# A change to a kernel

A Trainium2 kernel in raw Bass. Each change is traced through the code before it is run; then its result is given, and at the end why.

## The inputs

From the reference program:

~~~python
kernel_name = 'mk_seq_preln_d2_jaxref_r8_2044e9'
~~~

The reference program's inputs, by name, type and shape:

~~~text
L0_attn_hidden_states: float32 [8, 256, 128]
L0_attn_W_qkv: float32 [2048, 128]
L0_attn_conv_w: float32 [2048, 1, 4]
L0_attn_W_z: float32 [1024, 128]
L0_attn_W_b: float32 [16, 128]
L0_attn_W_a: float32 [16, 128]
L0_attn_dt_bias: float32 [16]
L0_attn_A_log: float32 [16]
L0_attn_norm_weight: float32 [64]
L0_attn_W_out: float32 [128, 1024]
L0_ffn_gate_w: float32 [8, 128]
L0_ffn_gate_b: float32 [8]
L0_ffn_w1: float32 [8, 128, 176]
L0_ffn_b1: float32 [8, 176]
L0_ffn_w3: float32 [8, 128, 176]
L0_ffn_b3: float32 [8, 176]
L0_ffn_w2: float32 [8, 176, 128]
L0_ffn_b2: float32 [8, 128]
L0_ffn_sw1: float32 [128, 176]
L0_ffn_sb1: float32 [176]
L0_ffn_sw3: float32 [128, 176]
L0_ffn_sb3: float32 [176]
L0_ffn_sw2: float32 [176, 128]
L0_ffn_sb2: float32 [128]
L1_attn_ln1_g: float32 [128]
L1_attn_ln1_b: float32 [128]
L1_attn_ln2_g: float32 [128]
L1_attn_ln2_b: float32 [128]
L1_attn_Wqkv: float32 [128, 384]
L1_attn_Wo: float32 [128, 128]
L1_attn_W1: float32 [128, 512]
L1_attn_b1: float32 [512]
L1_attn_W2: float32 [512, 128]
L1_attn_b2: float32 [128]
L1_ffn_shared_up: float32 [1, 128, 512]
L1_ffn_shared_down: float32 [1, 512, 128]
L1_ffn_routed_up: float32 [8, 128, 512]
L1_ffn_routed_down: float32 [8, 512, 128]
L1_ffn_router_w: float32 [128, 8]
~~~

## The kernel

This version passes the check below. Parts that the changes do not touch are left out, as marked.

~~~python
from contextlib import ExitStack
import numpy as np
import concourse.bass as bass
from concourse import mybir
F32 = mybir.dt.float32
BF16 = mybir.dt.bfloat16
ALU = mybir.AluOpType
ACT = mybir.ActivationFunctionType
X_AXIS = mybir.AxisListType.X
XY_AXIS = mybir.AxisListType.XY
P = 128
SEQS, SEQ = 8, 256
CH = SEQ // P
PAIRS, G = SEQS // 2, 2 * CH
KH, VH, DH = 8, 16, 64
QK_TILES, V_TILES = 4, 8
MIX = 2 * QK_TILES + V_TILES
NP = MIX // 2
TAPS = 4
BATCH = 4
NB = VH // BATCH
BLOCK = 32
QUADS = P // BLOCK
HEADS = CH * VH
# ... lines 25 to 29 left out
AG = 4
# ... lines 31 to 55 left out
MERGE64 = (7, 5, 6, 7)
# ... lines 57 to 63 stand in the diff
UP_ORDER = (*range(E, E + 4), *range(E), E + 4, E + 5)
# ... lines 65 to 80 left out
        for q, scale in enumerate((AD ** -0.5, 1.0)):
# ... lines 82 to 97 left out
def program(nc, t, out):
    with ExitStack() as ctx:
# ... lines 100 to 105 left out
        ident_bf = sb("ident_bf", [P, P], BF16)
        causal_bf = sb("causal_bf", [P, AG, P], BF16)
# ... lines 108 to 152 left out
        tt = carve(1, [HEADS, 2 * BLOCK])
# ... lines 154 to 199 left out
        hzT = w_eps[:, :, :].rearrange("p (m a) d -> p m (a d)", a=2)
# ... lines 201 to 232 left out
        act_pad = sb("act_pad", [P, 1])
# ... lines 234 to 240 left out
        ps = ctx.enter_context(nc.psum_tensor("ps", [P, 8, 512], F32))
        names = (
            "consts_in small_in w_ba_in w_mix_in w_z_in w_out_in tiles_cleared w_b_in w_c_in w_d_in m_down_in w2r_cleared setup_pool setup_dve setup_act "
            "alog_split "
            "act_step dve_step first_step inv_step dve_step2 pool_step2 "
            "x_loaded ln_loaded x_updated x1_stored d_ln_var d_ln_rstd d_h_ready d_hT_psum d_hT_ready "
# ... lines 247 to 253 stand in the diff
            "lg_psum shift_ready rexp_done rw_ready rwT_psum rwT_ready "
# ... lines 255 to 261 left out
        def after(engine, name, count):
            if count > 0:
                engine.wait_ge(s[name], count)
# ... lines 265 to 270 left out
        def up_bank(p, k):
# ... lines 272 to 277 stand in the diff
            return ap.unsqueeze(2).to_broadcast([ap.shape[0], ap.shape[1], n])
# ... lines 279 to 291 left out
        def _(sp):
# ... lines 293 to 299 left out
            for it in range(-2, SEQS):
# ... lines 301 to 308 left out
                if has_i:
                    sp.wait_ge(s["x_updated"], CH * (it + 1))
# ... lines 311 to 313 left out
                if it + 2 == SEQS - 1:
                    sp.wait_ge(s["mix_psum"], NP * SEQS)
                    sp.dma_start(w1, t["w1"]).then_inc(s["w1_in"], 16)
                if it + 1 == SEQS - 1:
                    sp.wait_ge(s["b64_psum"], 4 * SEQS)
                    sp.wait_ge(s["um_blocks"], QUADS * SEQS)
# ... lines 320 to 328 left out
            for it in range(PAIRS):
                if it + 1 < PAIRS:
                    sp.wait_ge(s["merged"], G * it + G)
# ... lines 332 to 339 left out
        def _(pool):
            pool.memset(half_power[:, :], -0.5)
            pool.memset(act_pad[:, :], 0.0).then_inc(s["act_step"], 1)
            pool.memset(rw[:, :, E:E + 1], 1.0)
            pool.memset(pool_pad[:, 0:1], 0.0).then_inc(s["setup_pool"], 1)
            def cleared_tiles():
                pool.memset(um[:, :, :], 0.0).then_inc(s["tiles_cleared"], 1)
                pool.memset(tt[:, :, :], 0.0).then_inc(s["tiles_cleared"], 1)
# ... lines 348 to 382 left out
            def weighted(i, b):
                pool.wait_ge(s["e_ready"], 4 * i + b // 2 + 1)
                hs = slice(BATCH * b, BATCH * (b + 1))
# ... lines 386 to 395 left out
            def unit_blocks(n, q):
                pool.wait_ge(s["uc_ready"], n + 1)
                after(pool, "e_psum", 4 * n)
                r = slice(BLOCK * q, BLOCK * (q + 1))
                pool.tensor_scalar(um[r, :, r], uc[r, :, :], -1.0, None, ALU.mult).then_inc(s["um_blocks"], 1)
# ... lines 401 to 405 left out
            for it in range(-2, SEQS):
                has_i, has_n, has_f = stages(it)
                i, n, f = it, it + 1, it + 2
# ... lines 409 to 421 stand in the diff
                    root_of_squares(i, 0)
# ... lines 423 to 426 left out
                if has_n:
# ... lines 428 to 430 left out
                    pool.wait_ge(s["um_blocks"], QUADS * n + 1)
                    unit_blocks(n, 3)
                    pool.wait_ge(s["um_blocks"], QUADS * n + 2)
# ... lines 434 to 440 left out
                if has_n:
                    unit_blocks(n, 0)
                    pool.wait_ge(s["um_blocks"], QUADS * n + 3)
                    unit_blocks(n, 1)
                    pool.wait_ge(s["um_blocks"], QUADS * n + 4)
                if has_f:
# ... lines 447 to 452 stand in the diff
            def pair_layers(it, more):
# ... lines 454 to 471 left out
        def _(act):
# ... lines 473 to 480 left out
                act.dma_start(ln_gb[:, j:j + 1], t[name].rearrange("(d a) -> d a", a=1)).then_inc(s["w_c_in"], 16)
# ... lines 482 to 487 stand in the diff
            def turned_norm(f):
                act.wait_ge(s["d_hT_psum"], f + 1)
                after(act, "z_psum", 4 * (f - 2))
                act.activation(hT3[:, f % 3, :], ps[:, 2, 0:SEQ], ACT.Copy).then_inc(s["d_hT_ready"], 1)
            def exponentials(f):
                act.wait_ge(s["exp_in_ready"], f + 1)
                after(act, "logdec_ready", f)
                act.activation(exp_out[:, :, :], exp_in[:, :, :], ACT.Exp).then_inc(s["exp_done"], 1)
# ... lines 496 to 512 left out
            def seed(f, p):
                act.wait_ge(s["mix_psum"], NP * f + p + 1)
# ... lines 515 to 518 left out
                for j in range(2):
                    m = 2 * p + j
                    act.activation(conv_tile(f, m), ps[:, PAIR_BANK[p], j * SEQ:(j + 1) * SEQ], ACT.Copy,
                                   scale=conv_w[:, m, TAPS - 1:TAPS]).then_inc(s["seeded"], 1)
            def silu(f, p):
                act.wait_ge(s["conv_done"], NP * f + p + 1)
# ... lines 525 to 528 left out
                act.activation(both, both, ACT.Silu).then_inc(s["qk_silu" if p < QK_TILES else "v_silu"], 1)
            def v_tokens(n, c, j):
                act.wait_ge(s["vtok_psum"], 4 * n + 2 * c + j + 1)
                after(act, "e_psum", 4 * (n - 1) + 2 * (c + 1))
                act.activation(v_tok[:, c, 8 * j:8 * (j + 1), :], ps[:, V_BANKS[j], :].rearrange("p (a b) -> p a b", b=DH),
                               ACT.Copy).then_inc(s["vtok_ready"], 1)
# ... lines 535 to 539 left out
            def diagonal_blocks(n, c):
                hs = slice(VH * c, VH * (c + 1))
                after(act, "b32_psum", 2 * n)
                after(act, "um_blocks", QUADS * n)
                for lo, hi in ((0, NB),) if c == 0 else ((0, NB - 1), (NB - 1, NB)):
                    act.wait_ge(s["at_ready"], CH * NB * n + NB * c + hi)
                    for q in range(QUADS):
                        r = slice(BLOCK * q, BLOCK * (q + 1))
                        act.activation(atc[r, hs, :].rearrange("p (g y) n -> p g y n", g=2)[:, :, 2 * lo:2 * hi, :],
                                       at[r, hs, r].rearrange("p (g y) n -> p g y n", g=2)[:, :, 2 * lo:2 * hi, :], ACT.Copy)\
                            .then_inc(s["atc_ready"], 1)
            def solved32(n, c):
                act.wait_ge(s["a32_psum"], 2 * n + c + 1)
                after(act, "b32_psum", 2 * n)
                act.wait_ge(s["sum_psum"], CH * NB * (n + 1))
                act.activation(xs32[:, VH * c:VH * (c + 1), :], ps[:, LEVEL32[c], :].rearrange("p (h d) -> p h d", d=BLOCK), ACT.Copy)\
                    .then_inc(s["x32_ready"], 1)
            def second_block(n):
                act.wait_ge(s["tt_ready"], n + 1)
                act.activation(tt[BLOCK:2 * BLOCK, :, BLOCK:2 * BLOCK], tt[BLOCK:2 * BLOCK, :, 0:BLOCK], ACT.Copy)\
                    .then_inc(s["t2_ready"], 1)
            def merged32(n, c):
                hs = slice(VH * c, VH * (c + 1))
                act.wait_ge(s["b32_psum"], 2 * n + c + 1)
# ... lines 564 to 570 stand in the diff
                hs = slice(VH * c + 8 * g, VH * c + 8 * (g + 1))
                act.wait_ge(s["a64_psum"], 4 * n + 2 * c + g + 1)
                after(act, "b64_psum", 4 * n)
                act.activation(xs64[64:128, hs, :], ps[64:128, LEVEL64[2 * c + g], :].rearrange("p (h d) -> p h d", d=DH), ACT.Copy)\
                    .then_inc(s["x64_ready"], 1)
            def merged64(n, c, g):
                hs = slice(VH * c + 8 * g, VH * c + 8 * (g + 1))
                act.wait_ge(s["b64_psum"], 4 * n + 2 * c + g + 1)
                act.activation(um[0:64, hs, 64:128], ps[0:64, MERGE64[2 * c + g], :].rearrange("p (h d) -> p h d", d=DH), ACT.Copy)\
                    .then_inc(s["u64_ready"], 1)
            def solutions(i, c):
# ... lines 582 to 586 left out
                for g in range(2):
                    act.wait_ge(s["e_psum"], 4 * i + 2 * c + g + 1)
                    act.activation(eps[:, 8 * g:8 * (g + 1), :], ps[:, 5 + g, :].rearrange("p (a b) -> p a b", b=DH), ACT.Copy)\
                        .then_inc(s["e_ready"], 1)
            def gate(i, c, j):
                act.wait_ge(s["z_psum"], 4 * i + 2 * c + j + 1)
                after(act, "hzT_psum", 4 * (i - 1) + 2 * c)
                act.activation(hz_slot(i, c)[:, 8 * j:8 * (j + 1), :],
                               ps[:, (7, 5)[j], :].rearrange("p (a b) -> p a b", b=DH), ACT.Silu)\
                    .then_inc(s["z_done"], 1)
            def end_state(i):
                act.wait_ge(s["s_psum"], i + 1)
                after(act, "qs_psum", 2 * i)
                act.activation(state[:, :, :], ps[:, 6, :].rearrange("p (a b) -> p a b", b=P), ACT.Copy)\
                    .then_inc(s["s_ready"], 1)
            def squares(i, c):
                act.wait_ge(s["hz_ready"], 4 * i + 2 * (c + 1))
                after(act, "o_var", CH * i + c)
# ... lines 605 to 615 stand in the diff
                act.activation(hT0, ps[:, FIRST_TURN[i > 0], :], ACT.Copy).then_inc(s["hT_ready"], 1)
# ... lines 617 to 624 left out
            def router(p, k):
                act.wait_ge(s["shift_ready"], p * N_RT + k + 1)
                act.activation(rexp[:, :, :], logit[:, :, :], ACT.Exp).then_inc(s["rexp_done"], 1)
            for it in range(-2, SEQS):
                has_i, has_n, has_f = stages(it)
                i, n, f = it, it + 1, it + 2
                if has_f:
# ... lines 632 to 639 stand in the diff
                    exponentials_of_a()
# ... lines 641 to 648 stand in the diff
                if has_n:
# ... lines 650 to 654 left out
                if has_n:
                    diagonal_blocks(n, 1)
                    for p in range(QK_TILES, NP):
# ... lines 658 to 683 left out
                if has_f:
                    seed(f, 0)
                    seed(f, 1)
# ... lines 687 to 692 stand in the diff
                    gate_of_tile(0, 8)
                if has_i:
                    turned_heads(i, 0, 1)
# ... lines 696 to 701 left out
                if has_n:
                    for c in range(CH):
                        for j in range(2):
# ... lines 705 to 713 stand in the diff
                    solved64(n, 0, 1)
# ... lines 715 to 751 left out
            turned_heads(SEQS - 1, 1, 0)
            hidden_tiles_of(0, 11)
            gate_of_tile(0, 12)
# ... lines 755 to 761 stand in the diff
                    src = ps[:, 7, :]
                    if gb is None:
                        act.activation(hT_m, src, ACT.Copy).then_inc(s["hT_ready"], 1)
                    else:
                        act.activation(hT, src, ACT.Identity, bias=ln_gb[:, 2 * gb + 1:2 * gb + 2],
                                       scale=ln_gb[:, 2 * gb:2 * gb + 1]).then_inc(s["hT_ready"], 1)
                def load_table(function):
                    act.wait_ge(s["act_step"], tables[0])
                    act.activation(act_pad[:, :], act_pad[:, :], function).then_inc(s["act_step"], 1)
                    tables[0] += 1
                def hidden(p, e, banks, half):
                    q = EXPERTS * p + e
                    for i in range(HT1):
                        act.wait_ge(s["mup_psum"], HT1 * q + i + 1)
                        act.activation(hid1[half][:, i, :], ps[:, banks[i], :], ACT.Gelu).then_inc(s["mgelu"], 1)
# ... lines 777 to 802 left out
                def probabilities(u):
                    if u >= 2:
                        act.wait_ge(s["av_psum"], it * UNITS + u - 1)
                    for j in range(4):
                        act.wait_ge(s["st_psum"], (it * UNITS + u) * 4 + j + 1)
                        act.activation(probsT[u % 2][:, j, :], ps[:, 4 + j, :], ACT.Exp).then_inc(s["probs_ready"], 1)
# ... lines 809 to 819 left out
                act.activation(a_outT, ps[:, 4, :], ACT.Copy).then_inc(s["aoT_ready"], 1)
# ... lines 821 to 839 left out
        def _(pe):
            pe.wait_ge(s["consts_in"], 16)
# ... lines 842 to 847 stand in the diff
                for c in range(CH):
# ... lines 849 to 858 left out
            def chunk_ends(n, f, has_f):
# ... lines 860 to 862 left out
                after(pe, "conv_done", NP * (n + 1))
# ... lines 864 to 867 left out
            def gate(i, n, c, j, has_i):
                if n == 0:
                    pe.wait_ge(s["w_z_in"], 16)
                if c == 1:
# ... lines 872 to 877 stand in the diff
                if p >= 5:
                    pe.wait_ge(s["conv_done"], NP * f + p - 1)
                elif not has_n:
                    pe.wait_ge(s["exp_in_ready"], f + 1)
                    pe.wait_ge(s["w_mix_in"], 16)
                elif p < 2:
                    pe.wait_ge(s["dm_ready"], CH * NB * n + p + 7)
                elif p == 2:
# ... lines 886 to 893 left out
            def decay_sums(n, k):
                if k < 2:
                    pe.wait_ge(s["conv_done"], NP * n + k + 1)
# ... lines 897 to 900 left out
                pe.matmul(ps[:, k % 2, :].rearrange("p (h n) -> p h n", h=BATCH), causal_bf[:, 0, :],
                          over_heads(ident_bf[:, :], BATCH), start=True, stop=False, skip_group_check=True)
# ... lines 903 to 905 left out
            def key_products(n, k):
# ... lines 907 to 912 stand in the diff
                    after(pe, "u64_ready", 4 * n)
                else:
                    pe.wait_ge(s["pt_ready"], CH * NB * n + k - 1)
                for g in range(2):
                    r = DH * g
                    mm = pe.matmul(ps[:, KK_BANKS[k % 2][g], 0:2 * P].rearrange("p (q n) -> p q n", q=2),
                                   mix_qk[n % 2][r:r + DH, QK_TILES + b, cs], mix_qk[n % 2][r:r + DH, b::QK_TILES, cs],
                                   start=True, stop=True)
# ... lines 921 to 930 stand in the diff
                    pe.wait_ge(s["ktok_ready"], n + 1)
# ... lines 932 to 936 left out
            def k_tokens(n):
                pe.wait_ge(s["vtok_ready"], 4 * n + 1)
                for m in range(QK_TILES):
                    mm = pe.transpose(ps[:, 2, m * P:(m + 1) * P], mix_qk[n % 2][:, QK_TILES + m, 0:P], ident)
# ... lines 941 to 946 stand in the diff
                pe.wait_ge(s["z_done"], 4 * n + 3 + c)
                for h in range(VH):
                    v = VH * c + h
                    o = slice(BLOCK * h, BLOCK * (h + 1))
                    pe.matmul(ps[32:64, LEVEL32[c], o], at[0:32, v, 32:64], tt[0:32, v, 0:32], start=True, stop=True)
                    mm = pe.matmul(ps[96:128, LEVEL32[c], o], at[64:96, v, 96:128], tt[64:96, v, 0:32], start=True, stop=True)
                mm.then_inc(s["a32_psum"], 1)
            def merge32(n, c):
                if c == 0:
                    pe.wait_ge(s["uc_ready"], n + 1)
                pe.wait_ge(s["x32_ready"], 2 * n + c + 1)
# ... lines 958 to 963 left out
                mm.then_inc(s["b32_psum"], 1)
            def solve_head64(n, c, g, h):
                v = VH * c + 8 * g + h
                return pe.matmul(ps[64:128, LEVEL64[2 * c + g], DH * h:DH * (h + 1)], at[0:64, v, 64:128], tt[0:64, v, :],
# ... lines 968 to 971 left out
                                 start=True, stop=True)
# ... lines 973 to 979 stand in the diff
            def solve_and_merge64(n, g):
                pe.wait_ge(s["u32_ready"], 2 * n + 2)
                pe.wait_ge(s["um_blocks"], QUADS * n + 2)
                pe.wait_ge(s["x64_ready"], 4 * n + 2 + g)
# ... lines 984 to 986 left out
                solving.then_inc(s["a64_psum"], 1)
                merging.then_inc(s["b64_psum"], 1)
            def merge64(n, g):
                pe.wait_ge(s["x64_ready"], 4 * n + 4)
                if g == 1:
                    pe.wait_ge(s["u64_ready"], 4 * n + 1)
# ... lines 993 to 995 left out
            def solve(i, c, g):
                if c == 0 and g == 0:
                    pe.wait_ge(s["u64_ready"], 4 * (i + 1))
                    pe.wait_ge(s["um_blocks"], QUADS * (i + 1))
# ... lines 1000 to 1002 left out
                if c == 1:
                    pe.wait_ge(s["r_ready"], 2 * (i + 1))
# ... lines 1005 to 1009 left out
                                   start=True, stop=True)
                mm.then_inc(s["e_psum"], 1)
            def outputs(i, c, g):
                pe.wait_ge(s["e_ready"], 4 * i + 2 * c + g + 1)
                if c == 0 and g == 0:
                    after(pe, "x_updated", CH * i)
                if c == 1 and g == 0:
                    pe.wait_ge(s["qs_done"], 2 * i + 2)
                for h in range(8):
                    v = 8 * g + h
# ... lines 1020 to 1022 left out
            def end_state(i):
                pe.wait_ge(s["ktok_ready"], i + 1)
                pe.wait_ge(s["we_ready"], NB * (i + 1))
                for m in range(QK_TILES):
                    for k in (m, m + QK_TILES):
                        r = DH * (k // QK_TILES)
                        mm = pe.matmul(ps[r:r + DH, 6, m * P:(m + 1) * P], k_tok[:, m, r:r + DH],
                                       w_eps[:, 2 * k:2 * k + 2, :].rearrange("p a b -> p (a b)"), start=True, stop=True)
                mm.then_inc(s["s_psum"], 1)
# ... lines 1032 to 1037 stand in the diff
                        mm = pe.matmul(ps[:, banks[g], m * P:(m + 1) * P], mix_qk[i % 2][r:r + DH, first + m, P:2 * P],
                                       state[r:r + DH, m, :], start=True, stop=True)
                        if m == QK_TILES - 1:
                            mm.then_inc(s[done], 1)
            def turn_heads(i, c, j):
                if j == 0:
# ... lines 1044 to 1070 stand in the diff
            def turn_first(i):
# ... lines 1072 to 1077 left out
            def route_first(p):
# ... lines 1079 to 1086 stand in the diff
                mm.then_inc(s["lg_psum"], 1)
            def up_tile(p, k):
                if p == 0 and k >= 2:
                    pe.wait_ge(s["prod_ready"], k - 1)
                elif p > 0 and k >= 3:
# ... lines 1092 to 1098 left out
            for it in range(-2, SEQS):
# ... lines 1100 to 1103 left out
                if has_n:
# ... lines 1105 to 1117 stand in the diff
                    decay_sums(n, 5)
# ... lines 1119 to 1121 left out
                    key_products(n, 5)
# ... lines 1123 to 1130 stand in the diff
                    solve(i, 0, 0)
# ... lines 1132 to 1144 left out
                if has_i:
                    pe.wait_ge(s["s_ready"], i + 1)
# ... lines 1147 to 1167 left out
                if has_i:
# ... lines 1169 to 1174 stand in the diff
                    up_tile(0, 8)
                if has_i:
                    turn_heads(i, 0, 1)
                if it == SEQS - 1:
                    up_tile(0, 9)
                if has_i:
                    project_out(i, n, 0, has_n)
# ... lines 1182 to 1198 left out
                if it == SEQS - 2:
                    pe.wait_ge(s["w1_in"], 16)
# ... lines 1201 to 1235 left out
            def pair_layers(it, more):
# ... lines 1237 to 1242 left out
                def route(src, w):
                    for c in range(G):
                        mm = pe.matmul(ps[:, 6, E * c:E * (c + 1)], src[:, c * P:(c + 1) * P], w, start=True, stop=True)
                    mm.then_inc(s["lg_psum"], 1)
# ... lines 1247 to 1250 left out
                else:
                    pe.wait_ge(s["x_updated"], CH * SEQS)
# ... lines 1253 to 1257 left out
                for c in range(G):
                    cs = slice(c * P, (c + 1) * P)
                    if c == 3:
                        pe.wait_ge(s["merged"], it * G + 1)
# ... lines 1262 to 1270 left out
                    if c >= 2:
                        pe.wait_ge(s["merged"], it * G + c - 1)
# ... lines 1273 to 1285 left out
                def down(p, e, bank, half, chunks=range(G)):
# ... lines 1287 to 1290 left out
                    for c in chunks:
                        for i in range(HT1):
                            mm = pe.matmul(ps[:, bank, c * P:(c + 1) * P], hid1[half][:, i, c * P:(c + 1) * P],
# ... lines 1294 to 1296 left out
                if it > 0:
                    pe.wait_ge(s["merged"], it * G + 2)
# ... lines 1299 to 1304 stand in the diff
                    pe.matmul(ps[:, c, 0:3 * P], hT[:, c * P:(c + 1) * P], a_wqkv, start=True, stop=True)\
# ... lines 1306 to 1436 left out
                mm.then_inc(s["wo_psum"], 1)
# ... lines 1438 to 1443 stand in the diff
                        .then_inc(s["fup_psum"], 1)
# ... lines 1445 to 1451 left out
                pe.wait_ge(s["m_down_in"], 16 * 2)
# ... lines 1453 to 1458 stand in the diff
                here = FIRST_LATE if more else EXPERTS
# ... lines 1460 to 1468 left out
        def _(dve):
            dve.wait_ge(s["setup_pool"], 1)
            def constants_of_masks():
                dve.wait_ge(s["consts_in"], 16)
                dve.tensor_copy(ident_bf[:, :], ident).then_inc(s["setup_dve"], 1)
                dve.tensor_copy(causal_bf[:, :, :], over_heads(con[:, C_CAUSAL:C_CAUSAL + P], AG)).then_inc(s["setup_dve"], 1)
# ... lines 1475 to 1491 left out
            def norm_after(me, src, dst, chunks, prefix, count):
                dve.wait_ge(s[prefix + "ln_rstd"], count)
# ... lines 1494 to 1506 left out
            def convolve(me, f, p):
# ... lines 1508 to 1518 left out
                ins.then_inc(s["conv_done"], 1)
# ... lines 1520 to 1578 left out
            def steps_of_inverse(me, n, first, last):
                if first == 0:
                    dve.wait_ge(s["atc_ready"], 3 * QUADS * (n + 1))
                    assert me.n == 0
                    me.did(dve.transpose(inv, atc[:, :, :].rearrange("p b i -> p i b")))
                for j in range(max(first, 1), last):
                    rows = BLOCK - 1 - j
                    tmp = inv_tmp[:, 0:rows * j].rearrange("p (i c) -> p i c", c=j)
                    me.settle()
                    me.did(dve.tensor_tensor(tmp, inv[:, j + 1:BLOCK, j:j + 1].to_broadcast([P, rows, j]),
                                             inv[:, j:j + 1, 0:j].to_broadcast([P, rows, j]), ALU.mult))
                    me.settle()
                    me.did(dve.tensor_tensor(inv[:, j + 1:BLOCK, 0:j], inv[:, j + 1:BLOCK, 0:j], tmp, ALU.subtract))
# ... lines 1592 to 1604 left out
            def gated(me, i, c, g):
                hs = slice(8 * g, 8 * (g + 1))
                if g == 0:
                    dve.wait_ge(s["z_done"], 4 * i + 2 * (c + 1))
                dve.wait_ge(s["o_psum"], 4 * i + 2 * c + g + 1)
                o = halves((7, 5)[g])
                if c == 1:
                    me.did(dve.tensor_tensor(qstate[:, hs, :], o, qstate[:, hs, :], ALU.add))
                    me.settle()
                    o = qstate[:, hs, :]
                dve.scalar_tensor_tensor(hz_slot(i, c)[:, hs, :], o, DH ** -0.5, hz_slot(i, c)[:, hs, :], ALU.mult, ALU.mult)\
                    .then_inc(s["hz_ready"], 1)
            def sum_squares(me, i, c):
                dve.wait_ge(s["hz_sq"], CH * i + c + 1)
                after(dve, "o_rstd_ready", CH * i + c)
                me.did(dve.tensor_reduce(ssq[:, :], squared(i), X_AXIS, ALU.add))
                me.settle()
                dve.tensor_scalar(ssq[:, :], ssq[:, :], 1.0 / DH, 1e-6, ALU.mult, ALU.add).then_inc(s["o_var"], 1)
            def residual(i, c):
# ... lines 1624 to 1626 left out
                dve.wait_ge(s["y_psum"], CH * i + c + 1)
                dve.tensor_tensor(x_res[:, c, :], ps[:, 6 + c, 0:P], x_in[:, c, :], ALU.add)\
                    .then_inc(s["x_updated"], 1)
            def take_state(me, i):
                for g in range(2):
                    hs = slice(8 * g, 8 * (g + 1))
                    dve.wait_ge(s["ks_psum"], 2 * i + g + 1)
                    if g == 0:
                        dve.wait_ge(s["gam_ready"], i + 1)
                    me.did(dve.tensor_tensor(kstate[:, hs, :], halves((7, 5)[g]), g16(i, hs), ALU.mult))
                    me.settle()
                    dve.tensor_tensor(v_tok[:, 1, hs, :], v_tok[:, 1, hs, :], kstate[:, hs, :], ALU.subtract)\
                        .then_inc(s["r_ready"], 1)
            def query_state(me, i):
                for g in range(2):
                    hs = slice(8 * g, 8 * (g + 1))
                    dve.wait_ge(s["qs_psum"], 2 * i + g + 1)
                    dve.tensor_tensor(qstate[:, hs, :], halves((6, 7)[g]), g16(i, hs), ALU.mult)\
                        .then_inc(s["qs_done"], 1)
# ... lines 1646 to 1651 left out
            def route(me, it, k, with_bias):
                dve.wait_ge(s["lg_psum"], it * N_RT + k + 1)
                lg = ps[:, FIRST_LOGITS[it > 0] if k == 0 else 6, 0:G * E].rearrange("p (c e) -> p c e", c=G)
                me.did(dve.tensor_reduce(rmax[:, :], lg, X_AXIS, ALU.max))
                me.settle()
                dve.tensor_tensor(logit[:, :, :], lg, over_last(rmax[:, :], E), ALU.subtract)\
                    .then_inc(s["shift_ready"], 1)
                dve.wait_ge(s["rexp_done"], it * N_RT + k + 1)
                me.did(dve.tensor_reduce(rsum[:, :], rexp[:, :, :], X_AXIS, ALU.add))
                me.settle()
                me.did(dve.reciprocal(rsum[:, :], rsum[:, :]))
                me.settle()
                me.did(dve.tensor_tensor(score[:, :, :], rexp[:, :, :], over_last(rsum[:, :], E), ALU.mult))
                me.settle()
                chosen = score
                if with_bias:
                    me.did(dve.tensor_tensor(biased[:, :, :], score[:, :, :], over_heads(gate_b[:, :], G), ALU.add))
                    me.settle()
                    chosen = biased
                dve.memset(pad[:, :], 0.0)
                for c in range(G):
                    me.did(dve.max(top[:, c, :], chosen[:, c, :]))
                me.settle()
                second = top[:, :, 1:2].to_broadcast([P, G, E])
                me.did(dve.tensor_tensor(over2[:, :, :], chosen[:, :, :], second, ALU.is_gt))
                me.did(dve.tensor_tensor(is2[:, :, :], chosen[:, :, :], second, ALU.is_equal))
                me.settle()
                me.did(dve.tensor_tensor_scan(rank[:, :, :].rearrange("p c e -> p (c e)"), reset,
                                              is2[:, :, :].rearrange("p c e -> p (c e)"), 0.0, ALU.mult, ALU.add))
                me.did(dve.tensor_reduce(room[:, :], over2[:, :, :], X_AXIS, ALU.add))
                me.settle()
                me.did(dve.tensor_scalar(room[:, :], room[:, :], -1.0, 2.0, ALU.mult, ALU.add))
                me.settle()
                me.did(dve.tensor_tensor(rank[:, :, :], rank[:, :, :], over_last(room[:, :], E), ALU.is_le))
                me.settle()
                me.did(dve.tensor_tensor(is2[:, :, :], is2[:, :, :], rank[:, :, :], ALU.mult))
                me.settle()
                me.did(dve.tensor_tensor(is2[:, :, :], is2[:, :, :], over2[:, :, :], ALU.add))
                me.settle()
                chosen_weights = rw[:, :, 0:E] if k == 0 else gates[:, :, :]
                dve.tensor_tensor(chosen_weights, score[:, :, :], is2[:, :, :], ALU.mult).then_inc(s["rw_ready"], 1)
            def product_of_tile(p, k):
                dve.wait_ge(s["gate_done"], p * UP0 + k + 1)
                if k % 2 == 0 and k >= (4 if p > 0 else 2):
                    dve.wait_ge(s["hid_ready"], p * UP0 // 2 + k // 2 - (1 if p > 0 else 0))
                dve.scalar_tensor_tensor(prod[prod_of(p, k)][:, k % 2, :], ps[:, up_bank(p, k), :],
                                         b1[:, UP_ORDER[k]:UP_ORDER[k] + 1], gate3[k % 3], ALU.add, ALU.mult)\
                    .then_inc(s["prod_ready"], 1)
            me = Steps(dve, s["first_step"], 0, 0)
            for it in range(-2, SEQS):
                has_i, has_n, has_f = stages(it)
                i, n, f = it, it + 1, it + 2
                lanes = Steps(dve, s["inv_step"], n, INV_STEPS)
# ... lines 1705 to 1730 left out
                if has_n:
                    products(me, n, 6)
# ... lines 1733 to 1772 stand in the diff
                    steps_of_inverse(lanes, n, 27, BLOCK - 1)
                    turned_inverse(lanes, n)
                if it == SEQS - 1:
                    product_of_tile(0, 9)
                if has_i:
                    residual(i, 0)
                if it == SEQS - 1:
                    product_of_tile(0, 10)
                    product_of_tile(0, 11)
# ... lines 1782 to 1798 left out
            def pair_layers(it, more):
# ... lines 1800 to 1826 left out
                for half in range(2):
# ... lines 1828 to 1831 left out
                    for e in range(E):
                        for c in chunks:
# ... lines 1834 to 1838 left out
                            else:
                                ins.then_inc(s["merged"], 1)
                    k = 2 * half + 1
                    dve.wait_ge(s["merged"], it * G + CH * (half + 1))
# ... lines 1843 to 1977 left out
~~~

## The check

Each version is built for the chip and then run in the instruction-level simulator with its race detector on. The run must end, and the outputs must be finite and agree with the reference within bounds. A version can fail by a data race, a semaphore race, a deadlock, NaN or inf, wrong values, a read of memory that it has not written, or a refusal by the build. The simulator fills memory that was never written with NaN and refuses most reads of bytes that still belong to an earlier tile.

## Change 1, to the kernel above

~~~diff
--- before.py
+++ after.py
@@ -57,7 +57,6 @@
 INV_STEPS = 2 * BLOCK - 2
 PAIR_BANK = (0, 1, 3, 4, 2, 4, 2, 4)
 KK_BANKS = ((3, 4), (5, 6))
-HT_BANKS = (6, 7)
 V_BANKS = (2, 4)
 BA_AT = 256
 FIRST_TURN, FIRST_LOGITS = (0, 7), (2, 6)
@@ -247,7 +246,7 @@
             "ba_psum exp_in_ready exp_done logdec_ready mix_psum seeded "
             "conv_done qk_silu v_silu z_psum z_done gam_psum gam_ready "
             "ktok_psum ktok_ready vtok_psum vtok_ready gm_ready sum_psum dm_ready kk_psum at_ready pt_ready "
-            "w1_in atc_ready t2_ready tt_ready uc_ready um_blocks a32_psum x32_ready b32_psum u32_ready a64_psum x64_ready "
+            "w1_in atc_ready t2_ready tt_ready uc_ready um_blocks a32_psum x32_ready b32_psum u32_ready tt32_ready a64_psum x64_ready "
             "b64_psum u64_ready e_psum e_ready we_ready s_psum s_ready o_psum hz_ready hz_sq o_var o_rstd_ready "
             "merged hn_ready ks_psum r_ready qs_psum qs_done hzT_psum hzT_ready y_psum "
             "pair_loaded ln_var ln_rstd norm_scaled h_ready hT_psum hT_ready "
@@ -272,6 +271,8 @@
             return 2 * (k % 3) if p > 0 else 3 * (k % 2)
         def prod_of(p, k):
             return (k // 2) % 2 if p > 0 else 0
+        def ht_bank(i, c):
+            return 7 if c == 1 and i == SEQS - 1 else 6
         def over_heads(ap, n):
             return ap.unsqueeze(1).to_broadcast([ap.shape[0], n, ap.shape[1]])
         def over_last(ap, n):
@@ -409,13 +410,12 @@
                 if has_f:
                     inverse_root_of_norm(f)
                 if it == -2:
-                    cleared_tiles()
                     pool.wait_ge(s["consts_in"], 16)
                 if has_n:
                     for k in range(5, CH * NB):
                         masked_decays(n, k)
                 if has_i:
-                    after(pool, "y_psum", CH * i)
+                    after(pool, "y_psum", CH * i - 1)
                     for b in range(NB):
                         weighted(i, b)
                 if has_i:
@@ -447,6 +447,7 @@
                     for k in range(2, NB + 1):
                         masked_decays(f, k)
                 if it == -2:
+                    cleared_tiles()
                     scaled_w_out()
                     weights_of_experts()
             me = Steps(pool, s["pool_step2"], 0, 0)
@@ -482,6 +483,8 @@
             act.dma_start(a_b2[:, :], t["a_b2"].partition_broadcast(P)).then_inc(s["w_c_in"], 16)
             act.dma_start(m_rt[:, :], t["router_w"]).then_inc(s["w_d_in"], 16)
             act.wait_ge(s["setup_pool"], 1)
+            act.wait_ge(s["act_step"], 1)
+            act.activation(act_pad[:, :], act_pad[:, :], ACT.Exp).then_inc(s["act_step"], 1)
             def exponentials_of_a():
                 act.wait_ge(s["alog_split"], 2)
                 act.activation(exp_a[:, :, :], exp_a[:, :, :], ACT.Exp).then_inc(s["setup_act"], 1)
@@ -564,7 +567,7 @@
                 after(act, "e_psum", 4 * n)
                 src = ps[:, LEVEL32[c], :].rearrange("p (h d) -> p h d", d=BLOCK)
                 act.wait_ge(s["t2_ready"], n + 1)
-                act.activation(tt[32:64, hs, 0:32], src[32:64], ACT.Copy)
+                act.activation(tt[32:64, hs, 0:32], src[32:64], ACT.Copy).then_inc(s["tt32_ready"], 1)
                 act.activation(um[64:96, hs, 96:128], src[64:96], ACT.Copy, scale=-1.0)
                 act.activation(um[0:32, hs, 32:64], src[0:32], ACT.Copy, scale=-1.0).then_inc(s["u32_ready"], 1)
             def solved64(n, c, g):
@@ -605,11 +608,9 @@
                 act.activation(squared(i), hz_slot(i, c), ACT.Square).then_inc(s["hz_sq"], 1)
             def turned_heads(i, c, j):
                 act.wait_ge(s["hzT_psum"], 4 * i + 2 * c + j + 1)
-                if c == 0:
-                    act.wait_ge(s["r_ready"], 2 * (i + 1))
-                else:
-                    act.wait_ge(s["y_psum"], CH * i + 1)
-                act.activation(hzT[:, 4 * j:4 * (j + 1), :], ps[:, HT_BANKS[c], :].rearrange("p (a b) -> p a b", b=P),
+                act.wait_ge(s["r_ready"], 2 * (min(i + c, SEQS - 1) + 1))
+                after(act, "y_psum", CH * i + c)
+                act.activation(hzT[:, 4 * j:4 * (j + 1), :], ps[:, ht_bank(i, c), :].rearrange("p (a b) -> p a b", b=P),
                                ACT.Copy).then_inc(s["hzT_ready"], 1)
             def turned_first(i):
                 act.wait_ge(s["hT_psum"], i * N_HT + 1)
@@ -632,8 +633,6 @@
                     turned_norm(f)
                 if has_n:
                     decay_matrix(n, 3)
-                if has_i and i > 0:
-                    turned_heads(i - 1, 1, 0)
                 if has_f:
                     exponentials(f)
                 if it == -2:
@@ -641,8 +640,6 @@
                     act.wait_ge(s["small_in"], 16 * 6)
                 if has_n:
                     decay_matrix(n, 4)
-                if has_i and i > 0:
-                    turned_heads(i - 1, 1, 1)
                 if it == SEQS - 1:
                     hidden_tiles_of(0, 3)
                     gate_of_tile(0, 4)
@@ -687,6 +684,9 @@
                     seed(f, 2)
                     seed(f, 3)
                     seed(f, 4)
+                if has_i and i > 0:
+                    turned_heads(i - 1, 1, 0)
+                    turned_heads(i - 1, 1, 1)
                 if has_i:
                     turned_heads(i, 0, 0)
                 if it == SEQS - 1:
@@ -705,9 +705,9 @@
                             gate(n, c, j)
                     if n == 0:
                         act.wait_ge(s["tiles_cleared"], 2)
+                    second_block(n)
                     solved32(n, 0)
                     solved32(n, 1)
-                    second_block(n)
                     merged32(n, 0)
                     merged32(n, 1)
                     solved64(n, 0, 0)
@@ -755,7 +755,7 @@
             turned_heads(SEQS - 1, 1, 1)
             gate_of_tile(0, 13)
             hidden_tiles_of(0, 13)
-            tables = [1]
+            tables = [2]
             def pair_layers(it, more):
                 def transpose_out(k, gb=None):
                     act.wait_ge(s["hT_psum"], it * N_HT + k + 1)
@@ -842,6 +842,10 @@
             for bank in LEVEL32:
                 for h in range(BATCH):
                     pe.transpose(ps[:, bank, h * P:(h + 1) * P], ident, ident)
+            def keep_busy(bank, count):
+                for _ in range(count):
+                    pe.matmul(ps[:, bank, :].rearrange("p (h n) -> p h n", h=AG), ident_bf[:, :], causal_bf[:, :, :],
+                              start=True, stop=True)
             def turn_norm(f):
                 pe.wait_ge(s["d_h_ready"], f + 1)
                 after(pe, "conv_done", NP * f - 1)
@@ -872,6 +876,8 @@
                     pe.wait_ge(s["z_done"], 4 * n + j + 1)
                 elif has_i:
                     pe.wait_ge(s["hz_ready"], 4 * i + 3 + j)
+                    if j == 0:
+                        after(pe, "x_updated", CH * i)
                 pe.matmul(ps[:, (7, 5)[j], :], hT3[:, n % 3, c * P:(c + 1) * P], w_z[:, 512 * j:512 * (j + 1)],
                           start=True, stop=True).then_inc(s["z_psum"], 1)
             def project(f, p, n, has_n):
@@ -907,6 +913,8 @@
                 c, b = k // NB, k % NB
                 cs = slice(c * P, (c + 1) * P)
                 if k == 0:
+                    pe.wait_ge(s["conv_done"], NP * n + 7)
+                    keep_busy(2, 7)
                     pe.wait_ge(s["qk_silu"], QK_TILES * (n + 1))
                     pe.wait_ge(s["conv_done"], NP * (n + 1))
                 elif k == 1:
@@ -921,10 +929,11 @@
                 mm.then_inc(s["kk_psum"], 1)
             def v_tokens(n, f, c, j, has_f):
                 if c == 0 and j == 0:
-                    pe.wait_ge(s["v_silu"], (NP - QK_TILES) * (n + 1))
                     pe.wait_ge(s["gam_ready"], n + 1)
                     if has_f:
                         pe.wait_ge(s["exp_in_ready"], f + 1)
+                    keep_busy(2, 6)
+                    pe.wait_ge(s["v_silu"], (NP - QK_TILES) * (n + 1))
                 elif c == 0:
                     pe.wait_ge(s["pt_ready"], CH * NB * (n + 1))
                 elif j == 0:
@@ -941,6 +950,8 @@
                 mm.then_inc(s["ktok_psum"], 1)
             def solve32(i, n, c, has_i):
                 if c == 0:
+                    pe.wait_ge(s["z_done"], 4 * n + 3)
+                    keep_busy(7, 10)
                     pe.wait_ge(s["tt_ready"], n + 1)
                     if n == 0:
                         pe.wait_ge(s["tiles_cleared"], 2)
@@ -973,7 +984,9 @@
             def solve64(i, n, g, has_i):
                 if g == 0 and has_i:
                     pe.wait_ge(s["x_updated"], CH * i + 1)
-                pe.wait_ge(s["u32_ready"], 2 * n + 1)
+                pe.wait_ge(s["tt32_ready"], 2 * n + 1)
+                if g == 1:
+                    pe.wait_ge(s["u32_ready"], 2 * n + 1)
                 for h in range(8):
                     mm = solve_head64(n, 0, g, h)
                 mm.then_inc(s["a64_psum"], 1)
@@ -1032,6 +1045,8 @@
             def from_state(i, first, banks, frees, done):
                 for free, count in frees:
                     pe.wait_ge(s[free], count)
+                    if free == "s_ready":
+                        keep_busy(banks[0], 5)
                 for m in range(QK_TILES):
                     for g in range(2):
                         r = DH * g
@@ -1044,27 +1059,26 @@
                     pe.wait_ge(s["hn_ready"], CH * i + c + 1)
                 if c == 0 and j == 0:
                     pe.wait_ge(s["e_ready"], 4 * (i + 1))
+                    after(pe, "hzT_ready", 4 * i)
                 elif c == 0:
                     pe.wait_ge(s["hzT_ready"], 4 * i + 1)
-                elif j == 0:
+                elif j == 1:
+                    pe.wait_ge(s["hzT_ready"], 4 * i + 3)
+                elif i + 1 < SEQS:
+                    pe.wait_ge(s["e_ready"], 4 * (i + 2))
+                else:
                     pe.wait_ge(s["hz_ready"], 4 * (i + 1))
-                    if i + 1 < SEQS:
-                        pe.wait_ge(s["u64_ready"], 4 * (i + 2))
-                else:
-                    pe.wait_ge(s["hzT_ready"], 4 * i + 3)
                 for m in range(4):
                     at_m = 8 * j + 2 * m
-                    mm = pe.transpose(ps[:, HT_BANKS[c], m * P:(m + 1) * P],
+                    mm = pe.transpose(ps[:, ht_bank(i, c), m * P:(m + 1) * P],
                                       hz_slot(i, c)[:, at_m:at_m + 2, :].rearrange("p a b -> p (a b)"), ident)
                 mm.then_inc(s["hzT_psum"], 1)
             def project_out(i, n, c, has_n):
                 pe.wait_ge(s["hzT_ready"], 4 * i + 2 * (c + 1))
                 if i == 0 and c == 0:
                     pe.wait_ge(s["norm_scaled"], 1)
-                if c == 1 and has_n:
-                    pe.wait_ge(s["u64_ready"], 4 * (i + 2))
-                if c == 1:
-                    pe.wait_ge(s["hz_ready"], 4 * i + 3)
+                if c == 1 and i + 1 < SEQS:
+                    pe.wait_ge(s["hz_ready"], 4 * (i + 1) + 3)
                 for m in range(V_TILES):
                     mm = pe.matmul(ps[:, 6 + c, 0:P], hzT[:, m, :], w_out[:, m, :], start=(m == 0), stop=(m == V_TILES - 1))
                 mm.then_inc(s["y_psum"], 1)
@@ -1079,8 +1093,6 @@
                 pe.wait_ge(s["w_b_in"], 16 * 10)
                 pe.wait_ge(s["w1_in"], 16)
                 pe.wait_ge(s["hT_ready"], p * N_HT + 1)
-                if p == 0:
-                    pe.wait_ge(s["hzT_ready"], 4 * (SEQS - 1))
                 for c in range(G):
                     mm = pe.matmul(ps[:, FIRST_LOGITS[p > 0], E * c:E * (c + 1)], hT0[:, c * P:(c + 1) * P], gate_w[:, :],
                                    start=True, stop=True)
@@ -1105,13 +1117,9 @@
                     decay_sums(n, 3)
                 if has_f:
                     beta_decay(f)
-                if has_i and i > 0:
-                    turn_heads(i - 1, 1, 0)
                 if has_n:
                     decay_sums(n, 4)
                     key_products(n, 3)
-                if has_i and i > 0:
-                    turn_heads(i - 1, 1, 1)
                 if it == SEQS - 1:
                     up_tile(0, 4)
                 if has_n:
@@ -1123,8 +1131,6 @@
                     decay_sums(n, 7)
                     key_products(n, 6)
                     key_products(n, 7)
-                if has_i and i > 0:
-                    project_out(i - 1, n, 1, has_n)
                 if has_f:
                     project(f, 0, n, has_n)
                 if has_i:
@@ -1169,6 +1175,10 @@
                     outputs(i, 1, 1)
                 if has_f:
                     project(f, 4, n, has_n)
+                if has_i and i > 0:
+                    turn_heads(i - 1, 1, 0)
+                    turn_heads(i - 1, 1, 1)
+                    project_out(i - 1, n, 1, has_n)
                 if has_i:
                     turn_heads(i, 0, 0)
                 if it == SEQS - 1:
@@ -1299,6 +1309,9 @@
                     up(it - 1, FIRST_LATE, FIRST_UP)
                     pe.wait_ge(s["merged"], it * G + G)
                     down(it - 1, FIRST_LATE, FIRST_DOWN, 0)
+                else:
+                    pe.wait_ge(s["merged"], it * G + 2)
+                    keep_busy(0, 20)
                 turn_tokens(1, h_tok, 4)
                 pe.wait_ge(s["w_c_in"], 16 * 9)
                 for c in range(G):
@@ -1438,6 +1451,8 @@
                 if it > 0:
                     up(it - 1, PROJ_LATE, PROJ_UP)
                     down(it - 1, PROJ_LATE, PROJ_DOWN, 1)
+                else:
+                    keep_busy(1, 20)
                 turn_tokens(2, h_tok, 5)
                 for i in range(HT1):
                     pe.matmul(ps[:, i, :], a_w1[:, i * P:(i + 1) * P], hT, start=True, stop=True)\
@@ -1453,6 +1468,8 @@
                 if it > 0:
                     up(it - 1, MLP_LATE, UP_BANKS)
                     down(it - 1, MLP_LATE, MLP_DOWN, 1)
+                else:
+                    keep_busy(0, 14)
                 turn_tokens(3, h_tok, 6)
                 route(hT_m, m_rt[:, :])
                 up(it, 0, UP_BANKS)
@@ -1733,40 +1750,40 @@
                     products(me, n, 7)
                 if it == SEQS - 1:
                     product_of_tile(0, 4)
+                if has_n:
+                    steps_of_inverse(lanes, n, 0, 9)
+                if has_i:
+                    gated(me, i, 0, 0)
+                    gated(me, i, 0, 1)
+                if it == SEQS - 1:
+                    product_of_tile(0, 5)
+                if has_n:
+                    steps_of_inverse(lanes, n, 9, 13)
+                if has_i:
+                    take_state(me, i)
+                if it == SEQS - 1:
+                    product_of_tile(0, 6)
+                if has_i:
+                    query_state(me, i)
+                if it == SEQS - 1:
+                    product_of_tile(0, 7)
+                if has_i:
+                    sum_squares(me, i, 0)
+                if it == SEQS - 1:
+                    route(me, 0, 0, True)
+                if has_n:
+                    steps_of_inverse(lanes, n, 13, 18)
+                if has_n:
+                    steps_of_inverse(lanes, n, 18, 22)
+                if has_i:
+                    gated(me, i, 1, 0)
+                    gated(me, i, 1, 1)
+                if it == SEQS - 1:
+                    product_of_tile(0, 8)
+                if has_n:
+                    steps_of_inverse(lanes, n, 22, 27)
                 if has_i and i > 0:
                     residual(i - 1, 1)
-                if has_n:
-                    steps_of_inverse(lanes, n, 0, 9)
-                if has_i:
-                    gated(me, i, 0, 0)
-                    gated(me, i, 0, 1)
-                if it == SEQS - 1:
-                    product_of_tile(0, 5)
-                if has_n:
-                    steps_of_inverse(lanes, n, 9, 13)
-                if has_i:
-                    take_state(me, i)
-                if it == SEQS - 1:
-                    product_of_tile(0, 6)
-                if has_i:
-                    query_state(me, i)
-                if it == SEQS - 1:
-                    product_of_tile(0, 7)
-                if has_i:
-                    sum_squares(me, i, 0)
-                if it == SEQS - 1:
-                    route(me, 0, 0, True)
-                if has_n:
-                    steps_of_inverse(lanes, n, 13, 18)
-                if has_n:
-                    steps_of_inverse(lanes, n, 18, 22)
-                if has_i:
-                    gated(me, i, 1, 0)
-                    gated(me, i, 1, 1)
-                if it == SEQS - 1:
-                    product_of_tile(0, 8)
-                if has_n:
-                    steps_of_inverse(lanes, n, 22, 27)
                 if has_i:
                     sum_squares(me, i, 1)
                 if has_n:
~~~

### Trace

1. Hunks in order.
- `HT_BANKS` goes; `ht_bank(i, c)` gives bank 6, except 7 for `(SEQS-1, 1)`.
- New semaphore `tt32_ready`, raised by the `tt[32:64, hs, 0:32]` copy in `merged32`.
- Pool: `cleared_tiles()` moves to the end of `it == -2`; the wait before `weighted` becomes `y_psum >= CH*i - 1`.
- ACT: an early Exp on `act_pad`, with `tables = [2]`.
- ACT `turned_heads`: new waits on `r_ready` and `y_psum`; the `(i-1, 1, j)` calls move to after `seed(f, 4)`; `second_block` moves ahead of `solved32`.
- PE: `keep_busy` dummy matmuls into banks 2, 2, 7, `banks[0]`, 0, 1, 0.
- PE `gate`: adds an `x_updated` wait. `solve64(g=0)` waits on `tt32_ready` in place of `u32_ready`.
- PE `turn_heads` and `project_out`: new waits, and the calls for `(i-1, 1)` move late. `route_first` loses its `hzT_ready` wait.
- DVE: `residual(i-1, 1)` moves after `steps_of_inverse(lanes, n, 22, 27)`.

2. `act_step`. Pool raises it to 1, the new Exp waits for 1 and raises it to 2, and `load_table` starts at 2. The counts agree. `act_pad` is written by the pool memset before the read.

3. `cleared_tiles` late. ACT and PE both wait `tiles_cleared >= 2` at `n == 0`, which is `it = -1`. `second_block(0)` stands after the ACT wait. `unit_blocks(0, q)` on pool runs at `it = -1`, and ACT's later use is gated. DVE's writes of `tt` lie in `turned_inverse`, which is left out.

4. `hzT` is a view of `w_eps`. Among its writers are `weighted` (pool) and `turned_heads` (ACT); among its readers are `end_state` and `project_out` (PE).
- `weighted(2, b)` waits `y_psum >= 3`: `project_out(1, 0)`, the last `hzT` read, issued in `it = 1`. `project_out(1, 1)` now comes later in `it = 2`, so the count fits.
- `turned_heads(1, 1, j)` in `it = 2` waits `r_ready >= 6`, `take_state(2)`. That waits `ks_psum` from `from_state`, which follows `s_ready` and so `end_state(2)`, the reader of `w_eps`.
- `turned_heads(2, 0, 0)` waits `y_psum >= 4`, `project_out(1, 1)`, which PE issues just before `turn_heads(2, 0, 0)`. No cycle.
- Last: `turned_heads(7, 1, j)` waits `r_ready >= 16`, `y_psum >= 15`, both reachable.

5. Bank 6 with `turn_heads(i-1, 1, j)` in `it = i`.
- `turn_heads(1, 1, 0)`: `i + 1 < SEQS`, waits `e_ready >= 12`, the ACT read of banks 5 and 6 in `solutions(2, 1)`.
- The read in `end_state(2)` is covered by the earlier PE wait on `s_ready`.
- `query_state(2)` g=0 reads bank 6 and is covered by `qs_done >= 2i+2` in `outputs(i, 1, 0)`, issued earlier.
- `j = 1` waits `hzT_ready >= 7`, the copy of `(1, 1, 0)`. `turn_heads(2, 0, 0)` waits `hzT_ready >= 8`, the copy of `(1, 1, 1)`.
Each reuse of bank 6 has its wait.

6. Bank 7 with `project_out(i-1, 1)`. In `it = 2` it waits `hz_ready >= 4*2 + 3 = 11`, which is `gated(2, 1, 0)`, whose first instruction reads bank 7 and is settled before the increment. `residual(1, 1)` then reads bank 7, waiting `y_psum >= 4`. The next bank 7 writer is `gate(2, 3, 0, 0)`, which now waits `x_updated >= 4`: counts run `(0,0)=1, (0,1)=2, (1,0)=3, (1,1)=4`. That is the right residual.

7. Cycle over `hn_ready` and `hz_slot`? `turn_heads(1, 1, 0)` needs `hn_ready >= 4`, which derives from `sum_squares(1, 1)` in `it = 1`. DVE `residual(1, 1)` blocks until `project_out(1, 1)`, needing `hz_ready >= 11` (DVE earlier), and ACT's copies after `seed(f, 4)`. Those seeds wait on `project(f, 0..4)`, all issued before on PE. ACT `gate(n=3, 1, j)` waits `hzT_psum >= 4*2 + 2 = 10`, after all of `turn_heads(1, 1)` (count 8). `gated(2, 1)` writes `hz_slot(2, 1)`, and `turn_heads(1, 1)` reads `hz_slot(1, 1)`. `hz_slot` is left out; `gate(2, 1, j)` already wrote slot `(2, 1)` in `it = 1` with `hzT_psum >= 6`, before `turn_heads(1, 1)` in either version, so the two slots are distinct.

8. The removed wait in `route_first(0)`: bank 2 is written, and `hzT` copies read banks 6 and 7 only, so that wait guarded no printed access here. `hT0` is left out.

9. `keep_busy` operands: bf16 `[128,128]` by `[128,4,128]`, 512 fp32 columns, one bank. DVE writes `ident_bf` and `causal_bf` at setup; `decay_sums`, which reads both, precedes `key_products` for the same `n`, but its waits are partly left out.
- `keep_busy(2, 7)` in `key_products(n, 0)`: `PAIR_BANK[6] = 2` is the last pair in bank 2, and `conv_done >= 8n + 7` covers its convolution.
- `keep_busy(2, 6)` in `v_tokens`: it follows the same bank waits as the real write to `V_BANKS[0] = 2`; only the data wait `v_silu` comes after.
- `keep_busy(7, 10)` in `solve32(c=0)`: `z_done >= 4n + 3` is `gate(n, 1, 0)`, the ACT read of bank 7.

10. `keep_busy(banks[0], 5)` in `from_state`. It fires directly after the `s_ready` entry of `frees`; entries after it are not yet waited. For the `ks` call `banks[0]` is 7 by `take_state`, last read by `gated(i, 0, 0)`. The `frees` lists are left out, so the order is unknown.

11. `solve64(g=0)` on `tt32_ready >= 2n + 1`. It reads `at[0:64, v, 64:128]` and `tt[0:64, v, :]`. `tt[32:64, hs, 0:32]` comes from the instruction carrying the new increment; `tt[32:64, :, 32:64]` from `second_block`, which `merged32` waits on by `t2_ready`. It writes `ps[64:128, LEVEL64[0]]`, while the two later copies of `merged32(n, 0)` still read `ps[64:96]` and `ps[0:32]` of `LEVEL32[0]`. Do the banks coincide? The constants are left out. The `z_done >= 4n + 3 + c` wait in `solve32` pairs `LEVEL32` with banks (7, 5). The added `if g == 1` wait on `u32_ready >= 2n + 1` fits `LEVEL64[1] = LEVEL32[0]`, and the `g == 0` wait on `x_updated >= CH*i + 1`, `residual(i, 0)`, points to bank 6 for `LEVEL64[0]`. The printed lines show no overlap.

12. `second_block` before `solved32`: it reads `tt[32:64, :, 0:32]` after `tt_ready` and writes columns 32:64. `solve32` reads `tt[0:32]` and `tt[64:96]`, disjoint. The earlier reader `solve64` of sequence `n-1` is ordered through `u64_ready`, waited on by `merged64`'s chain on ACT.

13. Bank 6 in `project_out(i, 0)` against `residual(i, 0)`: the next writer is `solve64(g=0)` with its `x_updated` wait, unchanged. The store waits `x_updated >= CH*(it+1)`; the sync loop blocks there until `residual(it, 1)` in the next trip, which was already the case, now later in that trip. Loads issued behind it on that queue are left out. The `w1` load at `it = 5` follows `x_updated >= 12`, reached late in `it = 6`; PE waits `w1_in` at line 1200, after the moved block, so no cycle shows.

14. Pair phase, `it == 0`. `keep_busy(0, 20)` follows `merged >= 2`, the same wait the `it > 0` branch takes before its own matmuls. `keep_busy(1, 20)` and `keep_busy(0, 14)` carry no wait of their own. The last readers of banks 1 and 0 and the preceding PE waits are left out.

15. No printed line yields a fault. The riskiest new access is `project_out(i-1, 1)` into bank 7, closed by `hz_ready >= 4*i + 3` before and `after(pe, "x_updated", CH * i)` behind. Open are the unguarded `keep_busy` calls of steps 10 and 14 and the banks of step 11, where a PSUM race is possible. The forecast is a pass, with a data race as the next most likely result.

Verdict before the run: it passes the check (chance of passing: 60 in 100).

### Result

The version deadlocked.

~~~text
DeadlockException: Deadlock detected!
simulate(): machine quiescent with 50 timeline(s) still parked — deadlock:
  core 0 I-1171: parked on SemWait { wait: SyncWait { sync_type: semaphore, id: 172, ant_name: Some("s_psum"), wait_mode: sem_ge_imm, wait_value: Some(2), wait_reg: None }, receive_overhead_ns: 4 }
  core 0 I-11797: parked on SemWait { wait: SyncWait { sync_type: semaphore, id: 174, ant_name: Some("o_psum"), wait_mode: sem_ge_imm, wait_value: Some(5), wait_reg: None }, receive_overhead_ns: 7 }
  core 0 I-265: parked on SemWait { wait: SyncWait { sync_type: semaphore, id: 177, ant_name: Some("o_var"), wait_mode: sem_ge_imm, wait_value: Some(3), wait_reg: None }, receive_overhead_ns: 8 }
[cut]
~~~

## Trying a fix

The printed part of the message shows `end_state(1)` on ACT at `s_psum >= 2`, `gated(1, 0, 0)` on DVE at `o_psum >= 5`, and likely Pool's `root_of_squares(1, 0)` at `o_var >= 3`; PE's own line is cut. The kept line `after(pe, "x_updated", CH * i)` in `outputs(1, 0, 0)` asks for 2, which only `residual(0, 1)` supplies. The change moved that residual behind `gated(1, ...)`, and `project_out(0, 1)` behind `outputs(1, 1, 1)`: PE and DVE wait for each other. The wait guarded bank 7 against a read that now comes later. The older read, `residual(i - 2, 1)`, is covered by the new `x_updated` wait in the previous trip's `gate`, and `residual(i - 1, 0)` by `solve64`. So the stale wait must go; moving the residual back would undo the change.

~~~diff
--- before.py
+++ after.py
@@ -1025,6 +1025,4 @@
             def outputs(i, c, g):
                 pe.wait_ge(s["e_ready"], 4 * i + 2 * c + g + 1)
-                if c == 0 and g == 0:
-                    after(pe, "x_updated", CH * i)
                 if c == 1 and g == 0:
                     pe.wait_ge(s["qs_done"], 2 * i + 2)
~~~

`outputs(1, 0, 0)` can now raise `o_psum` to 5, so `gated(1, ...)` runs, PE reaches `project_out(0, 1)`, and `residual(0, 1)` follows. Bank 7 stays ordered through `gate` and, for the merge copy, `u64_ready` in `solve`. The deadlock may have hidden a second fault: the left-out `squared` and `hz_slot`, the `frees` lists before `keep_busy`, or a load queued behind the later `x_updated` store. These leave moderate risk. Chance of passing: 77 in 100.

The patched version produced NaN or inf.

~~~text
NonfiniteError: dt.float32@act_pad_set:[[1, 128], [1, 1]]_acted has 128 nonfinite elements, 100%
~~~

### A second try, on top of the first

The run shows the first try was right: the deadlock is gone, and a fault it hid now shows. The message names `act_pad`, all 128 elements nonfinite after an ACTIVATE. `load_table` applies its function to `act_pad` in place, so values compound. From the memset's 0, four rounds alternating Exp and Gelu, likely one per pair, give Exp results near 1, 2.3, 10 and 20000: finite. The change's early Exp turns 0 into 1 first; the results become about 2.7, 15 and 3 million, and the fourth Exp overflows. The early Exp must therefore leave nearly 0. Filling `act_pad` with -30 does that, exp(-30) being about 1e-13, and keeps the table load. A zero scale in `load_table` would rest on which functions the left-out calls name.

~~~diff
--- before.py
+++ after.py
@@ -341,5 +341,5 @@
         def _(pool):
             pool.memset(half_power[:, :], -0.5)
-            pool.memset(act_pad[:, :], 0.0).then_inc(s["act_step"], 1)
+            pool.memset(act_pad[:, :], -30.0).then_inc(s["act_step"], 1)
             pool.memset(rw[:, :, E:E + 1], 1.0)
             pool.memset(pool_pad[:, 0:1], 0.0).then_inc(s["setup_pool"], 1)
~~~

After the early Exp, `act_pad` holds about 1e-13, so the later calls should follow practically the values of the version that passed. No wait, count or allocation changes. The run had reached the late table loads, which suggests that the sequence loop is free of deadlock. Remaining risk lies in the pair phase after the overflow and in the final comparison of values. Chance of passing: 88 in 100.

The patched version passed the check.

The second run bears out both patches together: the deadlock stayed away and `act_pad` stayed finite in the simulator (not run on a chip). Both cure, and nothing of the change is given up; taking a wait out adds no order. "So the stale wait must go" is too strong: a count of `CH * i - 1` would also be met in time. Moving the residual back alone would not have cured the deadlock, because it needs `project_out(0, 1)`, which still stands behind `outputs(1, 0, 0)`. How many table loads run, and in which order, was a guess at left-out calls. "The early Exp must therefore leave nearly 0" is too strong: bounding the input in `load_table` would do too, for functions finite at 0. In the printed lines `act_pad` feeds only its own ACTIVATEs, so its overflow alters no output shown there. The second patch keeps that scratch value finite by its starting value alone: the calls still work in place, and enough further calls could overflow it again.

## Why change 1 failed

A wait cannot be met by an increment queued behind something that depends on the waiter; the rule comes from the code. Before the change, `project_out(i - 1, n, 1, has_n)` stood before `solve(i, 0, 0)`, and `residual(i - 1, 1)` before `gated`, so the count arrived in time.

The Trainium skill, Debugging Trainium Hangs, names unsatisfiable semaphore waits as a cause of hangs, so a chip would hang too (not run).

The second fault has its own rule: an instruction that writes its result over its own input carries a value from call to call, so one more call can change every later value. Nothing in the printed code bounded `act_pad`; its starting value and the number and kind of the calls kept it finite before the change.

The trace in hindsight. No step listed every waiter on `x_updated` after `residual(i - 1, 1)` moved. Step 6 counted the increments correctly, with `(0,1)=2`, but tested them only against the new wait in `gate`. Step 13 added `solve64` and the store. Step 5 cited "`qs_done >= 2i+2` in `outputs(i, 1, 0)`" and passed over the `x_updated` wait printed just above it. Step 7 followed what `residual` waits for, never who waits for `residual`; unchanged waits were assumed still reachable. Setting `i = 1` in `outputs` would have shown it.

Step 2 checked the counts of `act_step` and that `act_pad` is written first, but not the values that the in-place calls carry on. Step 15's "No printed line yields a fault" is false.

Step 12 is wrong in a detail that had no part in either fault: `merged64` raises `u64_ready` and the printed waits on it are PE's, while ACT is ordered behind `solve64` by its wait on `a64_psum` in `solved64`.

The `keep_busy` calls of steps 10 and 14 and the `tt32_ready` wait of step 11 remain in the patched version, which passed the simulator; that settles nothing about the chip.

To carry over. When a change moves an incrementing instruction later in its engine's program, list every wait on that semaphore, unchanged ones included. For a middle trip, and for the first and last where they differ, check that nothing now queued ahead of the increment depends on the waiter. When it adds a call that works in place, follow the value through the later calls, not just the count.
